# A change to a kernel

A Trainium2 kernel in Tile for eight cores. Each change is traced through the code before it is run; then its result is given, and at the end why.

## The inputs

From the reference program:

~~~python
kernel_name = 'mk_adj_preln_d1_adj_r2_35d757'
~~~

The reference program's inputs, by name, type and shape, before any split over the cores:

~~~text
x: bfloat16 [64, 128, 512]
adj: bfloat16 [64, 128, 128]
L0_gnn_n2e_q_w: bfloat16 [512, 512]
L0_gnn_n2e_q_b: bfloat16 [512]
L0_gnn_n2e_k_w: bfloat16 [512, 512]
L0_gnn_n2e_k_b: bfloat16 [512]
L0_gnn_n2e_v_w: bfloat16 [512, 512]
L0_gnn_n2e_v_b: bfloat16 [512]
L0_gnn_e2n_q_w: bfloat16 [512, 512]
L0_gnn_e2n_q_b: bfloat16 [512]
L0_gnn_e2n_k_w: bfloat16 [512, 512]
L0_gnn_e2n_k_b: bfloat16 [512]
L0_gnn_e2n_v_w: bfloat16 [512, 512]
L0_gnn_e2n_v_b: bfloat16 [512]
L0_gnn_norm1_g: bfloat16 [512]
L0_gnn_norm1_b: bfloat16 [512]
L0_gnn_norm2_g: bfloat16 [512]
L0_gnn_norm2_b: bfloat16 [512]
L0_gnn_norm3_g: bfloat16 [512]
L0_gnn_norm3_b: bfloat16 [512]
L0_gnn_ffn_w1: bfloat16 [2048, 512]
L0_gnn_ffn_b1: bfloat16 [2048]
L0_gnn_ffn_w2: bfloat16 [512, 2048]
L0_gnn_ffn_b2: bfloat16 [512]
~~~

## The kernel

This version passes the check below.

~~~python
from contextlib import ExitStack
from concourse import bass, mybir
from concourse.masks import make_identity
BF = mybir.dt.bfloat16
F32 = mybir.dt.float32
ALU = mybir.AluOpType
ACTF = mybir.ActivationFunctionType
AX = mybir.AxisListType
NB = 8
GB = 2
NG = NB // GB
GT = GB * 128
D = 512
H = 8
NEG = 1.0e30
EPS = 1e-5
P = "L0_gnn_"
W6 = ["n2e_q_w", "n2e_k_w", "n2e_v_w", "e2n_q_w", "e2n_k_w", "e2n_v_w"]
def input_shard_spec():
    ab = ("core_a", "core_b")
    spec = {
        "x": (("core_a", "core_b", "hbm"), None, None),
        "adj": (("core_a", "core_b", "hbm"), None, None),
    }
    for w in W6[3:] + ["ffn_w1", "ffn_w2"]:
        spec[P + w] = (ab, "hbm")
    return spec
def kernel(tc, ins, outs):
    nc = tc.nc
    out = outs[0]
    x, adj = ins["x"], ins["adj"]
    groups = [list(range(8))]
    def after(inst, dep):
        tc.add_manual_dep(inst.ins, dep.ins.name,
                          mybir.DependencyInfo(mybir.DependencyClass.NoSync, mybir.DependencyReason.SCHED_ONLY),
                          reason="order")
    with ExitStack() as es:
        const = es.enter_context(tc.tile_pool(name="const", bufs=1))
        gp = es.enter_context(tc.tile_pool(name="grp", bufs=2))
        wk = es.enter_context(tc.tile_pool(name="wk", bufs=3))
        st = es.enter_context(tc.tile_pool(name="st", bufs=6))
        ps = es.enter_context(tc.tile_pool(name="ps", bufs=2, space=bass.MemoryType.PSUM))
        xall = const.tile([128, NB, D], BF, name="xall")
        adjs = wk.tile([128, NB, 128], BF, name="adjs", tag="pr")
        raw01 = gp.tile([128, 2, 4, D], BF, name="raw01", tag="gT", bufs=2)
        raw2 = gp.tile([128, 2, 4, D], BF, name="raw2", tag="gT", bufs=2)
        raw = [raw01[:, 0], raw01[:, 1], raw2[:, 0]]
        def ld_raw(eng, j):
            eng.dma_start(out=raw[j], in_=ins[P + W6[j]][:, :].rearrange("(o p) i -> p o i", p=128))
        def ld_x(eng, a, b):
            eng.dma_start(out=xall[:, a:b, :], in_=x[a:b].rearrange("b t d -> t b d"))
        vrow = const.tile([48, 128], BF, name="vrow")
        vecs = ["n2e_q_b", "n2e_k_b", "e2n_q_b", "e2n_k_b", "norm1_g", "norm1_b", "norm2_g", "norm2_b"]
        def ld_vec(eng, j):
            eng.dma_start(out=vrow[4 * j:4 * j + 4, :], in_=ins[P + vecs[j]][:].rearrange("(o p) -> o p", p=128))
        bc = {}
        def ld_bc(eng, v):
            t = const.tile([128, D], BF, name="bc_" + v)
            eng.dma_start(out=t[:], in_=ins[P + v][:].rearrange("(o d) -> o d", o=1).to_broadcast([128, D]))
            bc[v] = t
        stg3 = const.tile([128, 3, 256], BF, name="stg3")
        ident = const.tile([128, 128], BF, name="ident")
        make_identity(nc, ident[:])
        sy = nc.sync
        ld_x(sy, 0, 1)
        ld_raw(sy, 0)
        ld_x(sy, 1, 2)
        ld_raw(sy, 1)
        for j in range(4):
            ld_vec(sy, j)
        ld_raw(sy, 2)
        ld_bc(sy, "n2e_v_b")
        sy.dma_start(out=adjs[:, 0:2], in_=adj[0:2, :, :].rearrange("b n e -> n b e"))
        for j in range(3):
            sy.dma_start(out=stg3[:, j, :], in_=ins[P + W6[3 + j]][:, :])
        ld_x(sy, 2, 4)
        for j in range(4, 8):
            ld_vec(sy, j)
        sy.dma_start(out=vrow[32:48, :], in_=ins[P + "ffn_b1"][:].rearrange("(o p) -> o p", p=128))
        stg1 = wk.tile([128, 4, 256], BF, name="stg1", tag="pr")
        sy.dma_start(out=stg1[:], in_=ins[P + "ffn_w1"][:, :].rearrange("(b p) i -> p b i", p=128))
        stg2 = wk.tile([128, 1024], BF, name="stg2", tag="pr")
        sy.dma_start(out=stg2[:], in_=ins[P + "ffn_w2"][:, :])
        sy.dma_start(out=adjs[:, 2:8], in_=adj[2:8, :, :].rearrange("b n e -> n b e"))
        ld_x(sy, 4, 8)
        for v in ["e2n_v_b", "norm2_g", "norm2_b", "ffn_b2", "norm3_g", "norm3_b"]:
            ld_bc(sy, v)
        mhalf = const.tile([128, 1], F32, name="mhalf")
        nc.vector.memset(mhalf[:], -0.5)
        act0 = const.tile([128, 1], F32, name="act0")
        nc.scalar.activation(act0[:], mhalf[:], ACTF.Exp)
        warm = ps.tile([128, 4, 128], F32, name="warm", tag="av", bufs=1)
        for _ in range(8):
            nc.tensor.matmul(warm[:], ident[:], ident[:].rearrange("p (o n) -> p o n", o=1).to_broadcast([128, 4, 128]),
                             start=True, stop=True)
        def tp8(dst, blocks, eng, tag="tp"):
            t = ps.tile([128, 8, 128], BF, name="tp", tag=tag, bufs=3 if tag == "S" else 2)
            for i, b in enumerate(blocks):
                nc.tensor.transpose(t[:, i, :], b, ident[:])
            if eng is nc.scalar:
                return eng.copy(dst, t[:, 0:len(blocks), :])
            return eng.tensor_copy(dst, t[:, 0:len(blocks), :])
        def stats(src, k):
            s6 = st.tile([128, 6], F32, name="s6", tag="s6" + k)
            nc.vector.bn_stats(s6[:], src)
            mv = st.tile([128, 2], F32, name="mv", tag="mv" + k)
            nc.vector.bn_aggr(mv[:], s6[:])
            ve = st.tile([128, 1], F32, name="ve", tag="ve" + k)
            nc.vector.tensor_scalar(ve[:], mv[:, 1:2], EPS, None, ALU.add)
            rs = st.tile([128, 1], F32, name="rs", tag="rs" + k)
            nc.gpsimd.tensor_tensor(rs[:], ve[:], mhalf[:], ALU.pow)
            return mv, rs
        def transpose512(src, dst, scale=None, bias=None):
            t = ps.tile([128, 4, 128], BF, name="tp", tag="tp", bufs=2)
            for kc in range(4):
                nc.tensor.transpose(t[:, kc, :], src[:, kc * 128:(kc + 1) * 128], ident[:])
            if scale is None:
                nc.scalar.copy(dst, t[:])
            else:
                for kc in range(4):
                    nc.vector.tensor_scalar(dst[:, kc, :], t[:, kc, :], scale[:, kc:kc + 1], bias[:, kc:kc + 1],
                                            ALU.mult, ALU.add)
        G = [dict() for _ in range(NG)]
        def ln0(g):
            e = G[g]
            e["h"] = gp.tile([128, GB, D], BF, name="h", tag="h", bufs=4)
            e["hT"] = gp.tile([128, 4, GT], BF, name="hT", tag="hT", bufs=3)
            for b in range(GB):
                bg = g * GB + b
                mv, rs = stats(xall[:, bg, :], "0")
                nmr = st.tile([128, 1], F32, name="nmr")
                nc.vector.tensor_scalar(nmr[:], mv[:, 0:1], rs[:], -1.0, ALU.mult, ALU.mult)
                nc.scalar.activation(e["h"][:, b, :], xall[:, bg, :], ACTF.Relu, bias=nmr[:], scale=rs[:])
                transpose512(e["h"][:, b, :], e["hT"][:, :, b * 128:(b + 1) * 128])
        wqkv = [const.tile([128, 4, 4, 128], BF, name=f"wqkv{j}") for j in range(3)]
        wT = const.tile([128, 8, 768], BF, name="wT")
        w1T = const.tile([128, 8, 1024], BF, name="w1T")
        w2T = const.tile([128, 8, 1024], BF, name="w2T")
        def local_w(j):
            for kp in range(2):
                tp8(wqkv[j][:, 2 * kp:2 * kp + 2].rearrange("p k o d -> p (k o) d"),
                    [raw[j][:, oc, kc * 128:(kc + 1) * 128] for kc in (2 * kp, 2 * kp + 1) for oc in range(4)],
                    nc.vector if kp else nc.scalar, "S")
        ln0(0)
        local_w(0)
        vcol = const.tile([128, 48], F32, name="vcol")
        def ld_vcol(a, b):
            vt = ps.tile([128, 48], BF, name="vt", tag="tp", bufs=2)
            nc.tensor.transpose(vt[:, 0:b - a], vrow[a:b, :], ident[a:b, a:b])
            nc.vector.tensor_copy(vcol[:, a:b], vt[:, 0:b - a])
        qbs = const.tile([128, 2, 4], F32, name="qbs")
        kb = [vcol[:, 4:8], vcol[:, 12:16]]
        lng = [vcol[:, 16:20], vcol[:, 24:28]]
        lnb = [vcol[:, 20:24], vcol[:, 28:32]]
        fb1 = vcol[:, 32:48]
        local_w(1)
        ld_vcol(0, 48)
        nc.vector.tensor_scalar(qbs[:, 0, :], vcol[:, 0:4], 0.125, None, ALU.mult)
        nc.vector.tensor_scalar(qbs[:, 1, :], vcol[:, 8:12], 0.125, None, ALU.mult)
        mb = const.tile([128, NB, 128], BF, name="mb")
        nc.vector.tensor_scalar(mb[:, 0:2], adjs[:, 0:2], 1.0, NEG, ALU.subtract, ALU.mult)
        local_w(2)
        def wl1(j, kc, oc):
            return wqkv[j][:, kc, oc, :]
        def wr1(j, kc):
            return wqkv[j][:, kc, :, :]
        def wl2(j, kc, oc):
            o = j * 256 + (kc % 2) * 128
            return wT[:, oc * 2 + kc // 2, o:o + 128]
        def wr2(j, kc):
            o = j * 256 + (kc % 2) * 128
            return wT[:].rearrange("p (oc hh) f -> p hh oc f", hh=2)[:, kc // 2, :, o:o + 128]
        def w1l(kc, hc):
            o = (hc % 4) * 256 + (kc % 2) * 128
            return w1T[:, (hc // 4) * 2 + kc // 2, o:o + 128]
        def w2r(hc):
            o = (hc % 8) * 128
            return w2T[:].rearrange("p (oc hh) f -> p hh oc f", hh=2)[:, hc // 8, :, o:o + 128]
        def proj_T(dst, wl, src, scale, bias):
            for op in range(2):
                pt = ps.tile([128, 2, GT], F32, name="lin", tag="lin", bufs=2)
                for o in range(2):
                    for kc in range(4):
                        nc.tensor.matmul(pt[:, o, :], wl(kc, 2 * op + o), src[:, kc, :], start=kc == 0, stop=kc == 3)
                for o in range(2):
                    oc = 2 * op + o
                    nc.scalar.activation(dst[:, oc, :], pt[:, o, :], ACTF.Identity, bias=bias[:, oc:oc + 1], scale=scale)
                yield
        def proj_V(dst, wr, src, b, vb):
            pt = ps.tile([128, D], F32, name="lin", tag="lin", bufs=2)
            for kc in range(4):
                nc.tensor.matmul(pt[:], src[:, kc, b * 128:(b + 1) * 128], wr(kc), start=kc == 0, stop=kc == 3)
            nc.vector.tensor_tensor(dst[:, b, :], pt[:], vb[:], ALU.add)
            yield
        def score(qT, kT, b, bg, transposed_mask, gate):
            tk = slice(b * 128, (b + 1) * 128)
            pr = wk.tile([128, H, 128], BF, name="pr")
            sm = st.tile([128, H], F32, name="sm")
            nm = st.tile([128, H], F32, name="nm")
            sp = [ps.tile([128, 4, 128], F32, name=f"S{e}", tag="S", bufs=3) for e in range(2)]
            for e in range(2):
                if transposed_mask:
                    nc.tensor.matmul(sp[e][:], mb[:, bg, :],
                                     ident[:].rearrange("p (o n) -> p o n", o=1).to_broadcast([128, 4, 128]),
                                     start=True, stop=False)
                else:
                    nc.tensor.matmul(sp[e][:], ident[:], mb[:, bg:bg + 1, :].to_broadcast([128, 4, 128]),
                                     start=True, stop=False)
            for c in range(4):
                for e in range(2):
                    r = slice(e * 64, e * 64 + 64)
                    nc.tensor.matmul(sp[e][:, c, :], qT[r, c, tk], kT[r, c, tk], start=False, stop=c == 3)
            for e in range(2):
                nc.vector.tensor_reduce(nm[:, e * 4:e * 4 + 4], sp[e][:], AX.X, ALU.max, negate=True)
                for c in range(4):
                    k = e * 4 + c
                    ex = nc.scalar.activation(pr[:, k, :], sp[e][:, c, :], ACTF.Exp, bias=nm[:, k:k + 1], scale=1.0,
                                              accum_out=sm[:, k:k + 1])
                    if gate is not None:
                        after(ex, gate)
            return pr, sm, ex
        def av_ln(pr, sm, v, b, res):
            pT = wk.tile([128, H, 128], BF, name="pT")
            tp8(pT[:], [pr[:, k, :] for k in range(8)], nc.vector)
            rc = st.tile([128, H], F32, name="rc")
            nc.vector.reciprocal(rc[:], sm[:])
            av = ps.tile([128, 4, 2, 64], F32, name="av", tag="av", bufs=1)
            for c in range(4):
                for e in range(2):
                    h = 2 * c + e
                    nc.tensor.matmul(av[:, c, e, :], pT[:, e * 4 + c, :], v[:, b, h * 64:h * 64 + 64], start=True, stop=True)
            o = wk.tile([128, D], BF, name="o")
            rcb = rc[:].rearrange("p (e c o) -> p c e o", e=2, o=1).to_broadcast([128, 4, 2, 64])
            nc.vector.tensor_tensor(o[:].rearrange("p (c e k) -> p c e k", c=4, e=2), av[:], rcb, ALU.mult)
            r_ = wk.tile([128, D], BF, name="r_")
            nc.vector.tensor_tensor(r_[:], o[:], res, ALU.add)
            mv, rs = stats(r_[:], "a")
            z = wk.tile([128, D], BF, name="z", bufs=6)
            nc.vector.tensor_scalar(z[:], r_[:], mv[:, 0:1], rs[:], ALU.subtract, ALU.mult)
            return z
        def proj0(g):
            e = G[g]
            for nm_ in ("q1", "k1", "q2"):
                e[nm_] = gp.tile([128, 4, GT], BF, name=nm_, tag=nm_, bufs=3)
            e["v1"] = gp.tile([128, GB, D], BF, name="v1", tag="v1", bufs=3)
            yield from proj_T(e["q1"], lambda kc, oc: wl1(0, kc, oc), e["hT"], 0.125, qbs[:, 0, :])
            yield from proj_T(e["k1"], lambda kc, oc: wl1(1, kc, oc), e["hT"], 1.0, kb[0])
            for b in range(GB):
                yield from proj_V(e["v1"], lambda kc: wr1(2, kc), e["hT"], b, bc["n2e_v_b"])
        def projq2(g):
            e = G[g]
            yield from proj_T(e["q2"], lambda kc, oc: wl2(0, kc, oc), e["hT"], 0.125, qbs[:, 1, :])
        def ffn1(g, gate):
            e = G[g]
            e["gT"] = gp.tile([128, 16, GT], BF, name="gT", tag="gT", bufs=2)
            for hp in range(8):
                pt = ps.tile([128, 2, GT], F32, name="lin", tag="lin", bufs=2)
                for o in range(2):
                    for kc in range(4):
                        mm = nc.tensor.matmul(pt[:, o, :], w1l(kc, 2 * hp + o), e["nT"][:, kc, :], start=kc == 0, stop=kc == 3)
                        if gate is not None:
                            after(mm, gate)
                for o in range(2):
                    hc = 2 * hp + o
                    ge = nc.scalar.activation(e["gT"][:, hc, :], pt[:, o, :], ACTF.Gelu, bias=fb1[:, hc:hc + 1], scale=1.0)
                    if gate is not None:
                        after(ge, gate)
                e["ge"] = ge
                yield
        def ffn2(g):
            e = G[g]
            def chunk(b, q):
                bg = g * GB + b
                c = slice(q * 128, q * 128 + 128)
                i0 = nc.gpsimd.tensor_tensor(e["nb"][:, b, c], e["z2"][b][:, c], bc["norm2_g"][:, c], ALU.mult)
                nc.gpsimd.tensor_tensor(e["nb"][:, b, c], e["nb"][:, b, c], b2s[:, c], ALU.add)
                i1 = nc.gpsimd.tensor_tensor(xall[:, bg, c], xall[:, bg, c], bc["norm3_b"][:, c], ALU.add)
                for i in (i0, i1):
                    after(i, e["ge"])
            for b in range(GB):
                bg = g * GB + b
                tk = slice(b * 128, (b + 1) * 128)
                pt = ps.tile([128, D], F32, name="lin", tag="lin", bufs=2)
                for hc in range(16):
                    nc.tensor.matmul(pt[:], e["gT"][:, hc, tk], w2r(hc), start=hc == 0, stop=hc == 15)
                    if hc % 4 == 3:
                        chunk(b, hc // 4)
                        if hc < 15:
                            yield
                r3 = wk.tile([128, D], BF, name="r3")
                nc.vector.tensor_tensor(r3[:], pt[:], e["nb"][:, b, :], ALU.add)
                mv, rs = stats(r3[:], "f")
                t = wk.tile([128, D], BF, name="t")
                nc.vector.scalar_tensor_tensor(t[:], r3[:], mv[:, 0:1], bc["norm3_g"][:], ALU.subtract, ALU.mult)
                nc.vector.scalar_tensor_tensor(xall[:, bg, :], t[:], rs[:], xall[:, bg, :], ALU.mult, ALU.add)
                send(bg)
                yield
        fills = []
        def fill(n):
            while n > 0 and fills:
                try:
                    next(fills[0])
                    n -= 1
                except StopIteration:
                    fills.pop(0)
        def run(gen):
            for _ in gen:
                pass
        def tick(g, f1, nf):
            e = G[g]
            gate = G[g - 1]["ex2"] if g else None
            e["eT"] = gp.tile([128, 4, GT], BF, name="eT", tag="eT", bufs=2)
            e["k2"] = gp.tile([128, 4, GT], BF, name="k2", tag="k2", bufs=2)
            e["v2"] = gp.tile([128, GB, D], BF, name="v2", tag="v2", bufs=2)
            e["nT"] = gp.tile([128, 4, GT], BF, name="nT", tag="nT", bufs=3)
            e["nb"] = gp.tile([128, GB, D], BF, name="nb", tag="nb", bufs=4)
            sc = []
            for b in range(GB):
                sc.append(score(e["q1"], e["k1"], b, g * GB + b, True, None))
            fill(nf[0])
            z = [None] * GB
            f1g = ffn1(f1, sc[-1][2]) if f1 is not None else iter(())
            z[0] = av_ln(sc[0][0], sc[0][1], e["v1"], 0, e["h"][:, 0, :])
            fill(nf[1])
            z[1] = av_ln(sc[1][0], sc[1][1], e["v1"], 1, e["h"][:, 1, :])
            def some(n):
                for _ in range(n):
                    next(f1g, None)
            some(3)
            transpose512(z[0][:], e["eT"][:, :, 0:128], lng[0], lnb[0])
            some(3)
            transpose512(z[1][:], e["eT"][:, :, 128:256], lng[0], lnb[0])
            some(2)
            run(f1g)
            ge = G[f1]["ge"] if f1 is not None else None
            if g == 0:
                nc.vector.tensor_scalar(mb[:, 2:8], adjs[:, 2:8], 1.0, NEG, ALU.subtract, ALU.mult)
            run(proj_T(e["k2"], lambda kc, oc: wl2(1, kc, oc), e["eT"], 1.0, kb[1]))
            sc = []
            for b in range(GB):
                sc.append(score(e["q2"], e["k2"], b, g * GB + b, False, ge))
                run(proj_V(e["v2"], lambda kc: wr2(2, kc), e["eT"], b, bc["e2n_v_b"]))
            e["ex2"] = sc[-1][2]
            fill(nf[2])
            for b in range(GB):
                z[b] = av_ln(sc[b][0], sc[b][1], e["v2"], b, e["h"][:, b, :])
                fill(nf[3 + b])
            for b in range(GB):
                transpose512(z[b][:], e["nT"][:, :, b * 128:(b + 1) * 128], lng[1], lnb[1])
                e["z2"] = e.get("z2", []) + [z[b]]
                fill(nf[5 + b])
        NSB = 2
        fins = [nc.dram_tensor(f"fin{i}", [8, 128, D], BF) for i in range(NB - NSB)]
        fsb = [const.tile([128, 8, D], BF, name=f"fsb{i}") for i in range(NSB)]
        aps = [f[:, :, :] for f in fins] + [f[:] for f in fsb]
        snd3 = const.tile([128, 6, 128], BF, name="snd3")
        snd1 = wk.tile([128, 8, 128], BF, name="snd1", tag="pT")
        snd2 = wk.tile([128, 8, 128], BF, name="snd2", tag="pT")
        cc = es.enter_context(tc.collective(replica_groups=groups, shared_outs=[wT[:], w1T[:], w2T[:]] + aps, sems=3 + NB))
        tp8(snd3[:], [stg3[:, j, c * 128:(c + 1) * 128] for j in range(3) for c in range(2)], nc.vector)
        incs = []
        def gather(k, dst, src):
            incs.append(cc.remote_dma_broadcast_einops(dst[:], src[:].rearrange("p a o -> p (a o)"),
                                                       remote_sem=cc.sems[k], repeat="R p f -> S p R f"))
        gather(0, wT, snd3)
        tp8(snd1[:], [stg1[:, b, c * 128:(c + 1) * 128] for b in range(4) for c in range(2)], nc.vector)
        gather(1, w1T, snd1)
        tp8(snd2[:], [stg2[:, c * 128:(c + 1) * 128] for c in range(8)], nc.vector)
        gather(2, w2T, snd2)
        run(proj0(0))
        for k, dst in enumerate([wT, w1T, w2T]):
            cc.wait_inc(cc.sems[k], incs[k], acquire=[dst[:]])
        ln0(1)
        b2s = const.tile([128, D], BF, name="b2s")
        nc.vector.tensor_tensor(b2s[:], bc["norm2_b"][:], bc["ffn_b2"][:], ALU.add)
        ovd = out[:, :, :].rearrange("(r b) t d -> b r t d", r=8)
        ovs = out[:, :, :].rearrange("(r b) t d -> b t r d", r=8)
        def send(bg):
            f = aps[bg]
            dram = bg < NB - NSB
            inc = cc.remote_dma_broadcast_einops(f, xall[:, bg, :], remote_sem=cc.sems[3 + bg],
                                                 repeat="R p f -> S R p f" if dram else "R p f -> S p R f")
            cc.wait_inc(cc.sems[3 + bg], inc, acquire=[f])
            nc.sync.dma_start(out=(ovd if dram else ovs)[bg], in_=f)
        def ln0g(g):
            ln0(g)
            return
            yield
        fills.extend([projq2(0), proj0(1), ln0g(2), projq2(1), proj0(2), projq2(2)])
        tick(0, None, [4, 2, 4, 3, 3, 3, 3])
        fills.extend([ln0g(3)])
        fills.append(proj0(3))
        fills.append(projq2(3))
        fills.append(ffn2(0))
        tick(1, 0, [3, 2, 4, 3, 3, 2, 2])
        fill(100)
        fills.append(ffn2(1))
        tick(2, 1, [0, 0, 2, 1, 1, 1, 0])
        fills.append(ffn2(2))
        tick(3, 2, [3, 0, 3, 2, 2, 1, 0])
        fill(100)
        run(ffn1(3, G[3]["ex2"]))
        run(ffn2(3))
~~~

## The check

Each version is built for the chip and then run in the instruction-level simulator with its race detector on. The run must end, and the outputs must be finite and agree with the reference within bounds. A version can fail by a data race, a semaphore race, a deadlock, NaN or inf, wrong values, a read of memory that it has not written, or a refusal by the build. The simulator fills memory that was never written with NaN and refuses most reads of bytes that still belong to an earlier tile. Tile gives a tile its slot at its first write; tiles of one tag take their slots in the order in which the code first writes them, while other ready work may be reordered; a deadlock over slots is found when the kernel is built. The race detector takes semaphore waits and drains, with what follows from them, as order. Queue order serves between TensorE's matmuls and transposes, except in the row-tile case below; on another engine it does not order a compute instruction's write after an earlier compute instruction's read, whatever the distance. It also counts as data races, when nothing orders them, two engines on one PSUM bank and 32-partition quadrant, reads included; two matmuls from different row tiles of one tiling mode into one bank and quadrant; and two Pool instructions in which different Q7 cores both read or both write the same 16 partitions, the cores being counted from each operand's start partition. A wait on an engine's compute instruction covers its earlier compute instructions. Most reads of SBUF or PSUM bytes last written under another tensor's name are refused, padding included.

## Change 1, to the kernel above

~~~diff
--- before.py
+++ after.py
@@ -219,7 +219,7 @@
                     if gate is not None:
                         after(ex, gate)
             return pr, sm, ex
-        def av_ln(pr, sm, v, b, res):
+        def av_ln(pr, sm, v, b, res, zt):
             pT = wk.tile([128, H, 128], BF, name="pT")
             tp8(pT[:], [pr[:, k, :] for k in range(8)], nc.vector)
             rc = st.tile([128, H], F32, name="rc")
@@ -235,14 +235,14 @@
             r_ = wk.tile([128, D], BF, name="r_")
             nc.vector.tensor_tensor(r_[:], o[:], res, ALU.add)
             mv, rs = stats(r_[:], "a")
-            z = wk.tile([128, D], BF, name="z", bufs=6)
+            z = wk.tile([128, D], BF, name=zt, tag=zt, bufs=3 if zt == "z1" else 4)
             nc.vector.tensor_scalar(z[:], r_[:], mv[:, 0:1], rs[:], ALU.subtract, ALU.mult)
             return z
         def proj0(g):
             e = G[g]
             for nm_ in ("q1", "k1", "q2"):
-                e[nm_] = gp.tile([128, 4, GT], BF, name=nm_, tag=nm_, bufs=3)
-            e["v1"] = gp.tile([128, GB, D], BF, name="v1", tag="v1", bufs=3)
+                e[nm_] = gp.tile([128, 4, GT], BF, name=nm_, tag=nm_, bufs=2)
+            e["v1"] = gp.tile([128, GB, D], BF, name="v1", tag="v1", bufs=2)
             yield from proj_T(e["q1"], lambda kc, oc: wl1(0, kc, oc), e["hT"], 0.125, qbs[:, 0, :])
             yield from proj_T(e["k1"], lambda kc, oc: wl1(1, kc, oc), e["hT"], 1.0, kb[0])
             for b in range(GB):
@@ -306,49 +306,77 @@
         def run(gen):
             for _ in gen:
                 pass
-        def tick(g, f1, nf):
-            e = G[g]
-            gate = G[g - 1]["ex2"] if g else None
+        def alloc(g):
+            e = G[g]
             e["eT"] = gp.tile([128, 4, GT], BF, name="eT", tag="eT", bufs=2)
             e["k2"] = gp.tile([128, 4, GT], BF, name="k2", tag="k2", bufs=2)
             e["v2"] = gp.tile([128, GB, D], BF, name="v2", tag="v2", bufs=2)
-            e["nT"] = gp.tile([128, 4, GT], BF, name="nT", tag="nT", bufs=3)
-            e["nb"] = gp.tile([128, GB, D], BF, name="nb", tag="nb", bufs=4)
+            e["nT"] = gp.tile([128, 4, GT], BF, name="nT", tag="nT", bufs=2)
+            e["nb"] = gp.tile([128, GB, D], BF, name="nb", tag="nb", bufs=3)
+            e["z1"] = [None] * GB
+            e["z2"] = [None] * GB
+        gate = [None]
+        def s1(g, b):
+            e = G[g]
+            return score(e["q1"], e["k1"], b, g * GB + b, True, gate[0])
+        def s2(g, b):
+            e = G[g]
+            return score(e["q2"], e["k2"], b, g * GB + b, False, gate[0])
+        def a1(g, b, sc):
+            e = G[g]
+            e["z1"][b] = av_ln(sc[0], sc[1], e["v1"], b, e["h"][:, b, :], "z1")
+        def a2(g, b, sc):
+            e = G[g]
+            e["z2"][b] = av_ln(sc[0], sc[1], e["v2"], b, e["h"][:, b, :], "z2")
+        def eT(g, b):
+            transpose512(G[g]["z1"][b][:], G[g]["eT"][:, :, b * 128:(b + 1) * 128], lng[0], lnb[0])
+        def nT(g, b):
+            transpose512(G[g]["z2"][b][:], G[g]["nT"][:, :, b * 128:(b + 1) * 128], lng[1], lnb[1])
+        def kv2(g):
+            e = G[g]
+            yield from proj_T(e["k2"], lambda kc, oc: wl2(1, kc, oc), e["eT"], 1.0, kb[1])
+            for b in range(GB):
+                yield from proj_V(e["v2"], lambda kc: wr2(2, kc), e["eT"], b, bc["e2n_v_b"])
+        def tick(t):
+            n = t + 1
+            jobs = []
+            for b in range(GB):
+                if n < NG:
+                    jobs.append((s1, a1, n, b))
+                jobs.append((s2, a2, t, b))
             sc = []
-            for b in range(GB):
-                sc.append(score(e["q1"], e["k1"], b, g * GB + b, True, None))
-            fill(nf[0])
-            z = [None] * GB
-            f1g = ffn1(f1, sc[-1][2]) if f1 is not None else iter(())
-            z[0] = av_ln(sc[0][0], sc[0][1], e["v1"], 0, e["h"][:, 0, :])
-            fill(nf[1])
-            z[1] = av_ln(sc[1][0], sc[1][1], e["v1"], 1, e["h"][:, 1, :])
-            def some(n):
-                for _ in range(n):
-                    next(f1g, None)
+            for k, (S, A, g, b) in enumerate(jobs):
+                sc.append(S(g, b))
+                fill(2)
+                if k:
+                    _, A, g, b = jobs[k - 1]
+                    A(g, b, sc[k - 1])
+                    fill(2)
+            fill(1)
+            f = ffn1(t - 1, sc[-1][2]) if t else iter(())
+            def some(m):
+                if t:
+                    for _ in range(m):
+                        next(f, None)
+                else:
+                    fill(m)
+            some(2)
+            if n < NG:
+                eT(n, 0)
+            some(1)
+            _, A, g, b = jobs[-1]
+            A(g, b, sc[-1])
+            if n < NG:
+                eT(n, 1)
+            some(1)
+            nT(t, 0)
+            some(1)
+            if n < NG:
+                run(kv2(n))
+            nT(t, 1)
             some(3)
-            transpose512(z[0][:], e["eT"][:, :, 0:128], lng[0], lnb[0])
-            some(3)
-            transpose512(z[1][:], e["eT"][:, :, 128:256], lng[0], lnb[0])
-            some(2)
-            run(f1g)
-            ge = G[f1]["ge"] if f1 is not None else None
-            if g == 0:
-                nc.vector.tensor_scalar(mb[:, 2:8], adjs[:, 2:8], 1.0, NEG, ALU.subtract, ALU.mult)
-            run(proj_T(e["k2"], lambda kc, oc: wl2(1, kc, oc), e["eT"], 1.0, kb[1]))
-            sc = []
-            for b in range(GB):
-                sc.append(score(e["q2"], e["k2"], b, g * GB + b, False, ge))
-                run(proj_V(e["v2"], lambda kc: wr2(2, kc), e["eT"], b, bc["e2n_v_b"]))
-            e["ex2"] = sc[-1][2]
-            fill(nf[2])
-            for b in range(GB):
-                z[b] = av_ln(sc[b][0], sc[b][1], e["v2"], b, e["h"][:, b, :])
-                fill(nf[3 + b])
-            for b in range(GB):
-                transpose512(z[b][:], e["nT"][:, :, b * 128:(b + 1) * 128], lng[1], lnb[1])
-                e["z2"] = e.get("z2", []) + [z[b]]
-                fill(nf[5 + b])
+            if t:
+                gate[0] = G[t - 1]["ge"]
         NSB = 2
         fins = [nc.dram_tensor(f"fin{i}", [8, 128, D], BF) for i in range(NB - NSB)]
         fsb = [const.tile([128, 8, D], BF, name=f"fsb{i}") for i in range(NSB)]
@@ -386,18 +414,41 @@
             ln0(g)
             return
             yield
-        fills.extend([projq2(0), proj0(1), ln0g(2), projq2(1), proj0(2), projq2(2)])
-        tick(0, None, [4, 2, 4, 3, 3, 3, 3])
-        fills.extend([ln0g(3)])
-        fills.append(proj0(3))
-        fills.append(projq2(3))
-        fills.append(ffn2(0))
-        tick(1, 0, [3, 2, 4, 3, 3, 2, 2])
+        for g in range(NG):
+            alloc(g)
+        fills.extend([proj0(1), ln0g(2), projq2(0)])
+        sc = [s1(0, 0)]
+        fill(2)
+        sc.append(s1(0, 1))
+        a1(0, 0, sc[0])
+        fill(2)
+        a1(0, 1, sc[1])
+        nc.vector.tensor_scalar(mb[:, 2:8], adjs[:, 2:8], 1.0, NEG, ALU.subtract, ALU.mult)
+        fill(1)
+        eT(0, 0)
+        fill(1)
+        eT(0, 1)
+        fill(2)
+        run(kv2(0))
+        fills.extend([projq2(1), proj0(2), ln0g(3)])
+        tick(0)
         fill(100)
-        fills.append(ffn2(1))
-        tick(2, 1, [0, 0, 2, 1, 1, 1, 0])
-        fills.append(ffn2(2))
-        tick(3, 2, [3, 0, 3, 2, 2, 1, 0])
+        fills.extend([projq2(2), proj0(3)])
+        tick(1)
         fill(100)
-        run(ffn1(3, G[3]["ex2"]))
+        fills.extend([ffn2(0), projq2(3)])
+        tick(2)
+        fill(100)
+        fills.extend([ffn2(1)])
+        tick(3)
+        fill(100)
+        f, h = ffn2(2), ffn1(3, None)
+        for _ in range(4):
+            next(f)
+        for _ in range(4):
+            next(h)
+            next(h)
+            next(f, None)
+        run(f)
+        run(h)
         run(ffn2(3))
~~~

### Trace

1. The diff, hunk by hunk.
 - `av_ln` takes a tag `zt`. The single tag `z` (6 slots) becomes `z1` (3) and `z2` (4).
 - `proj0`: tags `q1`, `k1`, `q2`, `v1` go from 3 slots to 2.
 - `tick` is replaced by `alloc`, `s1`, `s2`, `a1`, `a2`, `eT`, `nT`, `kv2` and a new `tick(t)`, which mixes first-stage attention of group t+1 with second-stage attention of group t. `nT` goes 3 to 2 and `nb` 4 to 3. All exps take the gate `gate[0]`.
 - The driver gains a prologue, new fill lists and a tail that alternates `ffn2(2)` with `ffn1(3, None)`. Semaphores and PSUM tags keep their definitions.

2. Space. `z` grows by one slot of 1 KiB. `q1`, `k1`, `q2`, `v1`, `nT` and `nb` each lose one slot of 2 KiB. SBUF use falls. PSUM remains `av` 1, `tp` 2, `S` 3, `lin` 2, which is 8 banks of 2 KiB, as the Trainium skill's PSUM page allows.

3. Prologue: is `q2(0)` complete before `s2(0, 0)`? The fills are `[proj0(1), ln0g(2), projq2(0)]`. `proj0` yields 2+2+2 = 6 times, `ln0g` never, `projq2` twice: 8. The prologue calls `fill` with 2, 2, 1, 1, 2 = 8. The eighth yield follows the last `activation` of `projq2(0)`, so `q2(0)` is fully written. `run(kv2(0))` writes `k2(0)` and `v2(0)` after `eT(0, 0)` and `eT(0, 1)`. `proj0(0)`, which sets `e["q2"]`, ran earlier. This closes.

4. Mask and tag `pr` (3 slots, shared by `adjs`, `stg1`, `stg2`). `s1(0,0)` and `s1(0,1)` read `mb` 0 and 1, written early, and their `pr` tiles take the slots of `stg1` and `stg2`, whose readers are the `tp8` calls before. `mb[:, 2:8]` is written before `tick(0)`, where `s1(1, 0)` reads `mb` 2; that write also frees `adjs`. In a tick the scores run one ahead of `A`, so two `pr` tiles are live in three slots.

5. Tick 0. Jobs are (s1,1,0), (s2,0,0), (s1,1,1), (s2,0,1). `s1(1,·)` needs `q1(1)` and `k1(1)`, done in the prologue. Fill calls are 2, then 4 three times, then 1: 15. The list holds 2+6+0 = 8 yields, so it is used up; `v1(1)` was written before `a1(1,0)`. `a1(1,0)` is emitted at k=1 and `a1(1,1)` at k=3, so `eT(1,0)` and `eT(1,1)` read written tiles. `kv2(1)` comes after both.

6. Two slots for `q1`, `k1`, `v1`. `proj0(2)` in tick 0 reuses the group 0 slots, whose readers `s1(0,·)` and `a1(0,·)` were in the prologue. `proj0(3)` in tick 1 reuses group 1, last read by `s1(1,·)` and `a1(1,·)` in tick 0. `q2(2)`, written in tick 1, follows `s2(0,·)` of tick 0; `q2(3)`, written in tick 2, follows `s2(1,·)` of tick 1. No later reader exists.

7. `alloc` for all four groups up front: does it exhaust slots? No: a slot is given at first write. `nT(2)` is written in tick 2, after `ffn1(0)` in tick 1; `nT(3)` in tick 3, after `ffn1(1)` in tick 2. Each tick calls `some` with 2, 1, 1, 1, 3 = 8, the number of yields of `ffn1`, so all eight `hp` trips are emitted and `ge` is the last. `nb(3)` is written after the loop over `nb(0)` in tick 2. `eT`, `k2`, `v2` of group g+2 follow the readers of group g by at least a tick.

8. Tag `gT`: `gT(0)` and `gT(1)` replace `raw01` and `raw2`, read by `local_w`. `gT(2)` in tick 3 needs `ffn2(0)` finished: it is, in tick 2. `gT(3)` in the tail needs `ffn2(1)` finished: `fill(100)` after tick 3 does that.

9. Tag `z1` (3): the fourth tile `z1(1,1)` needs the slot of `z1(0,0)`, read by `eT(0,0)` in the prologue. Later ones follow alike.

10. Tag `z2` (4). `z2(2,0)` in tick 2 is emitted at k=3, after `fill` calls 2+4+4+2 = 12, which exceed the 8 yields of `ffn2(0)`; both `z2(0,·)` are finished. In tick 3 there are two jobs. `a2(3,0)` follows 4 yields of `ffn2(1)`, so the four chunks of b=0 have read `z2(1,0)`. `a2(3,1)` follows 2+2+2+1 = 7 yields, one short of 8: `chunk(1, 3)` of `ffn2(1)`, the last reader of `z2(1,1)`, is emitted only by the later `fill(100)`.
 Is that a deadlock? `z2(3,1)` waits for a slot until `chunk(1,3)` has run. The instruction of that chunk that reads `z2(1,1)` is Pool work that also reads `bc["norm2_g"]`, writes the existing `nb(1)`, and has as its only gate `G[1]["ge"]` from tick 2. It needs neither `z2(3,1)` nor anything after it, and it is the first write of no tile. Releases depend on all traced accessors and scheduling happens after tracing, so this ready work may go first. No cycle.

11. The same pause leaves `ffn2(1)` with its `lin` tile open (hc 0 to 11 issued) while `ffn1(2)` emits eight `lin` tiles. Can two slots stick? One slot is left for `ffn1`, released by its Gelus; and hc 12 to 15 need only `gT(1)` and `w2T`, so they are ready anyway. Slots come from a free pool. The accumulation is safe: the PSUM page states that a start clears bits only in its own bank, and the two tiles are in different banks.

12. The tail opens the same situation: four `next(f)` finish b=0 of `ffn2(2)`, then `next(h)` twice and `next(f, None)` once, four times. `h` gets 8 calls and `f` its other 4. One `lin` tile of `f` and one of `h` are live. `gT(2)` and `gT(3)` are the two `gT` slots. `chunk` reads `G[2]["ge"]`, set in tick 3. `ffn2(3)` reads `G[3]["ge"]`, set by `run(h)` at the latest.

13. Gates: could they form a cycle? In tick 2 exps follow `G[0]["ge"]`, in tick 3 `G[1]["ge"]`; `ffn1(t-1)` follows the tick's last exp. Each edge points backward in the code. `kv2(n)` takes `lin` behind gated `ffn1` tiles, but the last exp of tick t reads `k2(t)`, written a tick earlier, so it does not wait on `kv2(n)`.

14. Sends go in order 0 to 7 on every core: `ffn2(0)` to `ffn2(3)` run in sequence, each with b=0 then b=1. `xall` is changed only in `ffn2`, from tick 2 on, after `ln0g(3)` in tick 0. Names: `eT`, `nT`, `h`, `f`, `g` at kernel scope collide with no free variable of a nested function, and `score` keeps its own `gate` parameter.

15. Operands and engines are the passing ones; only order and slot counts change. The riskiest new access is the write of `z2(3,1)` ahead of its slot's last reader; the independence of `i0 = nc.gpsimd.tensor_tensor(e["nb"][:, b, c], e["z2"][b][:, c], ...)` closes it. If a fault exists, a slot deadlock there or on `lin` is the likeliest. The forecast is a pass.

Verdict before the run: it passes the check (chance of passing: 77 in 100).

### Result

The version passed the check.

## Why change 1 passed

A near version read memory that it had not written, or went out of bounds:

~~~text
concourse.bass_interp.WorkerFailure: Worker process crashed during simulation: 2 (exit code 1), 3 (exit code 1), 5 (exit code 1), 6 (exit code 1), 7 (exit code 1), 8 (exit code 1)
Worker 2 raised RuntimeError: Attempt to read data for sbuf tensor mb_261 (id: 44) accessed memory that's uninitialized
(The other workers' errors are in this exception's `raised`, and on stderr.)
~~~

From that version to this one:

~~~diff
--- before.py
+++ after.py
@@ -424,4 +424,5 @@
         fill(2)
         a1(0, 1, sc[1])
+        nc.vector.tensor_scalar(mb[:, 2:8], adjs[:, 2:8], 1.0, NEG, ALU.subtract, ALU.mult)
         fill(1)
         eT(0, 0)
~~~

The place most easily broken is the second mask. The old `tick` built `mb[:, 2:8]` under `if g == 0:`; this change deletes that block, and the only other write of `mb` covers `mb[:, 0:2]`. The new driver must therefore write the rest before any score of blocks 2 to 7. It does so after `a1(0, 1, sc[1])` with `nc.vector.tensor_scalar(mb[:, 2:8], adjs[:, 2:8], 1.0, NEG, ALU.subtract, ALU.mult)`. The first reader comes later: in `tick(0)`, `s1(1, 0)` calls `score` with block `1 * GB + 0` = 2, whose opening matmuls read `mb[:, bg, :]`. Tile orders that read after the write.

The near version differs by that one line. Its worker 2 stops with "sbuf tensor mb_261 ... accessed memory that's uninitialized", which is the read of a block from 2 up with no writer. The rule, that a matmul may not read never-written memory, comes from the check and the message.

The reduced slot counts also hold. Each reused tile's readers need nothing from the tile that waits: for `z2(3,1)`, the last reader of `z2(1,1)` is `chunk(1, 3)` of `ffn2(1)`, which depends only on work of earlier ticks.

On a chip. No chip run of this version is shown, and a pass in the simulator leaves that open.

The trace in hindsight. The forecast was right. Step 4 decides it: it places the write of `mb[:, 2:8]` before `s1(1, 0)` reads block 2, though step 15 ranks another access as riskiest. One step is false. Step 10 says that `z2(2,0)` in tick 2 "is emitted at k=3, after `fill` calls 2+4+4+2 = 12"; its job is `jobs[1]`, so `a2(2,0)` is emitted at k=2, after 2+4+2 = 8. That only equals the 8 yields of `ffn2(0)`, but the eighth follows its last `send`, so both `z2(0,·)` are still finished by then. The recounts of 8 prologue yields, 15 fills in tick 0 up to its `fill(1)` and 7 before `a2(3,1)` agree; step 5 leaves out the 8 more that `some` asks for through `fill(m)` in tick 0, when the list is already used up. The pass settles the slot doubts of steps 10 and 11.

To carry over. When a loop body with a first-trip special case is replaced by a prologue and a new loop, list each write in the deleted block and find its new place before the first reader.
